# Rescheduling the GNN layer's turn plan: earlier attention slabs, later segment sums, and a hand-ordered TensorE tail for the last node blocks

A Trainium2 kernel in raw Bass, reviewed for correctness before it was run.

## The reference

~~~python
import numpy as np
import jax
import jax.numpy as jnp
def _softmax(x, axis=-1):
    return jax.nn.softmax(x, axis=axis)
def _gelu(x):
    return jax.nn.gelu(x, approximate=True)
def _silu(x):
    return jax.nn.silu(x)
def _sigmoid(x):
    return jax.nn.sigmoid(x)
def _layernorm(x, axis=-1, eps=1e-05):
    m = jnp.mean(x, axis=axis, keepdims=True)
    v = jnp.var(x, axis=axis, keepdims=True)
    return (x - m) / jnp.sqrt(v + eps)
def _scatter_add(tgt, idx, src, axis=0):
    return tgt.at[idx].add(src)
def _segment_sum(src, seg, n):
    return jax.ops.segment_sum(src, seg, n)
kernel_name = 'mk_gnn_resnorm_d1_gnn_r8_62d724'
def setup_inputs(seed: int=0):
    np.random.seed(seed)
    _w = jnp.asarray
    def _rec_inputs():
        import jax
        import jax.numpy as jnp
        _gk = jax.random.key(seed)
        x = -0.0003929 + 0.9999 * jax.random.normal(jax.random.fold_in(_gk, 1), (8192, 256), jnp.float32)
        src = jax.random.randint(jax.random.fold_in(_gk, 2), (131072,), 0, 8192, jnp.int32)
        dst = jax.random.randint(jax.random.fold_in(_gk, 3), (131072,), 0, 8192, jnp.int32)
        _o = jnp.argsort(dst, stable=True)
        src = src[_o]
        dst = dst[_o]
        edge_attr_64 = 8.74812e-05 + 1.00005 * jax.random.normal(jax.random.fold_in(_gk, 12), (131072, 64), jnp.float32)
        return (x, src, dst, edge_attr_64)
    x, src, dst, edge_attr_64 = _rec_inputs()
    def _L0_gnn_setup():
        import math
        import jax, jax.numpy as jnp
        import numpy as np
        N, C, E, ED, B, H = (8192, 256, 131072, 64, 256, 4)
        NPG = N // B
        BN_EPS = 1e-05
        def _bn(h, gamma, beta):
            return h * (gamma / jnp.sqrt(1.0 + BN_EPS)) + beta
        key = jax.random.key(seed)
        ks = jax.random.split(key, 16)
        g = lambda k, shape, fan: (jax.random.normal(k, shape) / np.sqrt(fan)).astype(jnp.float32)
        x = jax.random.normal(ks[0], (N, C), dtype=jnp.float32)
        edge_index = jax.random.randint(ks[1], (2, E), 0, N)
        edge_attr = jax.random.normal(ks[2], (E, ED), dtype=jnp.float32)
        batch = jnp.repeat(jnp.arange(B), NPG)
        return {'x': x, 'edge_attr': edge_attr, 'w_e': g(ks[3], (ED, C), ED), 'b_e': jnp.zeros((C,), jnp.float32), 'w1': g(ks[4], (C, C), C), 'b1': jnp.zeros((C,), jnp.float32), 'w2': g(ks[5], (C, C), C), 'b2': jnp.zeros((C,), jnp.float32), 'bn1_g': jnp.ones((C,), jnp.float32), 'bn1_b': jnp.zeros((C,), jnp.float32), 'in_w': g(ks[6], (3 * C, C), C), 'in_b': jnp.zeros((3 * C,), jnp.float32), 'out_w': g(ks[7], (C, C), C), 'out_b': jnp.zeros((C,), jnp.float32), 'bn2_g': jnp.ones((C,), jnp.float32), 'bn2_b': jnp.zeros((C,), jnp.float32), 'm_w1': g(ks[8], (C, 2 * C), C), 'm_b1': jnp.zeros((2 * C,), jnp.float32), 'm_w2': g(ks[9], (2 * C, C), 2 * C), 'm_b2': jnp.zeros((C,), jnp.float32), 'bn3_g': jnp.ones((C,), jnp.float32), 'bn3_b': jnp.zeros((C,), jnp.float32), 'edge_index': edge_index, 'batch': batch}
    _L0_gnn_all = _L0_gnn_setup()
    _L0_gnn_in = {k: v for k, v in _L0_gnn_all.items() if k in ('w_e', 'b_e', 'w1', 'b1', 'w2', 'b2', 'bn1_g', 'bn1_b', 'in_w', 'in_b', 'out_w', 'out_b', 'bn2_g', 'bn2_b', 'm_w1', 'm_b1', 'm_w2', 'm_b2', 'bn3_g', 'bn3_b')}
    del _L0_gnn_all
    return {'x': x, 'src': src, 'dst': dst, 'edge_attr_64': edge_attr_64, 'L0_gnn_w_e': _L0_gnn_in['w_e'], 'L0_gnn_b_e': _L0_gnn_in['b_e'], 'L0_gnn_w1': _L0_gnn_in['w1'], 'L0_gnn_b1': _L0_gnn_in['b1'], 'L0_gnn_w2': _L0_gnn_in['w2'], 'L0_gnn_b2': _L0_gnn_in['b2'], 'L0_gnn_bn1_g': _L0_gnn_in['bn1_g'], 'L0_gnn_bn1_b': _L0_gnn_in['bn1_b'], 'L0_gnn_in_w': _L0_gnn_in['in_w'], 'L0_gnn_in_b': _L0_gnn_in['in_b'], 'L0_gnn_out_w': _L0_gnn_in['out_w'], 'L0_gnn_out_b': _L0_gnn_in['out_b'], 'L0_gnn_bn2_g': _L0_gnn_in['bn2_g'], 'L0_gnn_bn2_b': _L0_gnn_in['bn2_b'], 'L0_gnn_m_w1': _L0_gnn_in['m_w1'], 'L0_gnn_m_b1': _L0_gnn_in['m_b1'], 'L0_gnn_m_w2': _L0_gnn_in['m_w2'], 'L0_gnn_m_b2': _L0_gnn_in['m_b2'], 'L0_gnn_bn3_g': _L0_gnn_in['bn3_g'], 'L0_gnn_bn3_b': _L0_gnn_in['bn3_b']}
def reference(x, src, dst, edge_attr_64, L0_gnn_w_e, L0_gnn_b_e, L0_gnn_w1, L0_gnn_b1, L0_gnn_w2, L0_gnn_b2, L0_gnn_bn1_g, L0_gnn_bn1_b, L0_gnn_in_w, L0_gnn_in_b, L0_gnn_out_w, L0_gnn_out_b, L0_gnn_bn2_g, L0_gnn_bn2_b, L0_gnn_m_w1, L0_gnn_m_b1, L0_gnn_m_w2, L0_gnn_m_b2, L0_gnn_bn3_g, L0_gnn_bn3_b):
    import jax
    import jax.numpy as jnp
    def _L0_gnn_ref(x, edge_attr, w_e, b_e, w1, b1, w2, b2, bn1_g, bn1_b, in_w, in_b, out_w, out_b, bn2_g, bn2_b, m_w1, m_b1, m_w2, m_b2, bn3_g, bn3_b, edge_index, batch):
        import math
        import jax, jax.numpy as jnp
        import numpy as np
        N, C, E, ED, B, H = (8192, 256, 131072, 64, 256, 4)
        NPG = N // B
        BN_EPS = 1e-05
        def _bn(h, gamma, beta):
            return h * (gamma / jnp.sqrt(1.0 + BN_EPS)) + beta
        src, dst = (edge_index[0], edge_index[1])
        ea = edge_attr @ w_e + b_e
        msg = jax.nn.relu(x[src] + ea)
        agg = jax.ops.segment_sum(msg, dst, num_segments=N)
        t = x + agg
        h_local = jax.nn.relu(t @ w1 + b1) @ w2 + b2
        h_local = _bn(h_local + x, bn1_g, bn1_b)
        hd = x.reshape(B, NPG, C)
        qkv = hd @ in_w.T + in_b
        q, k, v = jnp.split(qkv, 3, axis=-1)
        dh = C // H
        rs = lambda a: a.reshape(B, NPG, H, dh).transpose(0, 2, 1, 3)
        q, k, v = (rs(q), rs(k), rs(v))
        scores = jnp.einsum('bhqd,bhkd->bhqk', q, k) / np.sqrt(dh)
        attn = jax.nn.softmax(scores, axis=-1)
        o = jnp.einsum('bhqk,bhkd->bhqd', attn, v).transpose(0, 2, 1, 3).reshape(B, NPG, C)
        h_attn = (o @ out_w.T + out_b).reshape(N, C)
        h_attn = _bn(h_attn + x, bn2_g, bn2_b)
        out = h_local + h_attn
        out = out + (jax.nn.relu(out @ m_w1 + m_b1) @ m_w2 + m_b2)
        return _bn(out, bn3_g, bn3_b)
    edge_index = jnp.stack([src, dst])
    batch0 = jnp.zeros((8192,), jnp.int32)
    x = _layernorm(x + _L0_gnn_ref(x, edge_attr_64, L0_gnn_w_e, L0_gnn_b_e, L0_gnn_w1, L0_gnn_b1, L0_gnn_w2, L0_gnn_b2, L0_gnn_bn1_g, L0_gnn_bn1_b, L0_gnn_in_w, L0_gnn_in_b, L0_gnn_out_w, L0_gnn_out_b, L0_gnn_bn2_g, L0_gnn_bn2_b, L0_gnn_m_w1, L0_gnn_m_b1, L0_gnn_m_w2, L0_gnn_m_b2, L0_gnn_bn3_g, L0_gnn_bn3_b, edge_index, batch0), axis=-1)
    return x
_drawn_inputs = setup_inputs
def setup_inputs(seed=0):
    import zlib
    import numpy as np
    out = dict(_drawn_inputs(seed))
    spreads = {'L0_gnn_b_e': (0.0, 0.1),
     'L0_gnn_b1': (0.0, 0.724),
     'L0_gnn_b2': (0.0, 0.568),
     'L0_gnn_bn1_g': (1.0, 0.2),
     'L0_gnn_bn1_b': (0.0, 0.624),
     'L0_gnn_in_b': (0.0, 0.464),
     'L0_gnn_out_b': (0.0, 0.577),
     'L0_gnn_bn2_g': (1.0, 0.554),
     'L0_gnn_bn2_b': (0.0, 0.637),
     'L0_gnn_m_b1': (0.0, 0.8),
     'L0_gnn_m_b2': (0.0, 0.697),
     'L0_gnn_bn3_g': (1.0, 0.2),
     'L0_gnn_bn3_b': (0.0, 0.8)}
    factors = {}
    for name, (base, spread) in spreads.items():
        noise = np.random.default_rng([zlib.crc32(name.encode()), seed]).standard_normal(out[name].shape)
        drawn = base * np.exp(spread * noise) if base else spread * noise
        out[name] = jnp.asarray(drawn.astype(out[name].dtype))
    for name, factor in factors.items():
        out[name] = (out[name] * factor).astype(out[name].dtype)
    return out
~~~

## The kernel before

This version passed the check below.

Parts that the change does not touch are left out, as marked.

~~~python
from contextlib import ExitStack
import concourse.bass as bass
from concourse import mybir
fp32 = mybir.dt.float32
i32 = mybir.dt.int32
u8 = mybir.dt.uint8
ALU = mybir.AluOpType
ACT = mybir.ActivationFunctionType
AX = mybir.AxisListType
N, C, E, ED = 8192, 256, 131072, 64
H, NPG = 4, 32
DH = C // H
CC = C // 128
P = 128
TG = 8
GE = TG * P
NG = E // GE
PG = TG // 2
NP = NG * PG
IT = 32
GI = NG // IT
TI = GI * PG // 2
ND = NP // 2
NB = N // IT
NX = 7
NM = 8
NEA = 3
AHEAD = 3
SLACK = 1
BN_SCALE = 1.0 / (1.0 + 1e-5) ** 0.5
LN_EPS = 1e-5
PER = N // NG
SUB = 4
TS = TG // SUB
W = P // SUB
GW = 2 * NPG
FULL = 512
NJ = N // FULL
RB = FULL // P
V_INB, V_B1, V_B2, V_G1, V_A1, V_OB, V_G2, V_A2, V_MB1, V_MB2, V_G3, V_A3 = (
    0, 6, 8, 10, 12, 14, 16, 18, 20, 24, 26, 28)
NV = 30
NXT, NOT = 3, 2
ROWS, LOADED = 2 * P, 16
SP_ROWS, SP_TURNS, SP_LEAD = 9, 242, 9
ACT_ROWS, ACT_CYCLE, ACT_LEAD = 5, 50, 6
SCALE_TURN, FOLD_TURN, BIAS_TURN = 9, 11, 12
HEADS = {"q": (0, 1), "k": (2, 3), "sc": (4, 6), "soft": (5, 7), "v": (8, 9), "av": (11, 13)}
HEADS_EARLY = {"q": (0, 1), "k": (2, 3), "sc": (4, 5), "soft": (5, 6), "v": (7, 8), "av": (9, 10)}
def heads_base(J):
    return max(16 * J - 12, 12 * J)
BLOCKS = [(FULL * J, FULL) for J in range(12)] + [
    (6144 + 256 * n, 256) for n in range(6)] + [(7680 + 128 * n, 128) for n in range(4)]
NODES = {"w1": (0, 1), "B": (3, 5), "z": (4, 6), "m1": (7, 8, 9, 10), "m2": (11, 13),
         "T": (14, 15), "log": (15, 16), "y": (16, 17), "xn": (8, 9), "out": (17, 18)}
NODES_256 = {"w1": (0,), "B": (1,), "z": (2,), "m1": (2, 3), "m2": (4,), "T": (5,), "log": (6,),
             "y": (7,), "xn": (2,), "out": (8,)}
FIRST_256 = {12: 211, 13: 217, 14: 223, 15: 229, 16: 235, 17: 243}
NODES_128 = {
    18: {"w1": (247,), "B": (248,), "z": (249,), "m1": (249,), "m2": (250,), "T": (251,),
         "log": (252,), "y": (253,), "xn": (247,), "out": (254,)},
    19: {"w1": (250,), "B": (251,), "z": (252,), "m1": (252,), "m2": (253,), "T": (254,),
         "log": (255,), "y": (256,), "xn": (), "out": (257,)},
    20: {"w1": (254,), "B": (255,), "z": (256,), "m1": (256,), "m2": (257,), "T": (258,),
         "log": (259,), "y": (260,), "xn": (252,), "out": (261,)},
    21: {"w1": (256,), "B": (257,), "z": (258,), "m1": (258,), "m2": (259,), "T": (260,),
         "log": (260,), "y": (261,), "xn": (), "out": (262,)},
}
LASTB = 21
SUMS = {2 * n + 1: n for n in range(NG)}
TURNS = 264
CHUNKS = {"w1": CC, "B": CC, "m1": 2 * CC, "m2": CC}
def sp_turn(i):
    return 1 + i * SP_TURNS // (SP_ROWS * ROWS)
def act_turn(i):
    return 3 + i // ROWS * ACT_CYCLE + i % ROWS * (ACT_CYCLE - ACT_LEAD - 1) // ROWS
FETCHED = [2 * (sp_turn(ROWS * (n + 1) - 1) + SP_LEAD) + 1 for n in range(SP_ROWS)]
FETCHED += [2 * (act_turn(ROWS * (n + 1) - 1) + ACT_LEAD) for n in range(ACT_ROWS)]
GATHERED = [q for q in range(NP) if q not in FETCHED]
def uses(b, stage):
    w = BLOCKS[b][1]
    if stage == "T":
        return max(1, w // 256)
    return max(1, CHUNKS[stage] * w // FULL)
def before(b, stage):
    return sum(uses(n, stage) for n in range(b))
def chunks(b, stage, use):
    w = BLOCKS[b][1]
    per = CHUNKS[stage] // uses(b, stage)
    return [(per * use + n, slice(n * w, (n + 1) * w)) for n in range(per)]
def nodes_in(turn, stages):
    found = []
    for b in range(len(BLOCKS)):
        if b < 12:
            plan, base = NODES, 16 * b + 19
        elif b < 18:
            plan, base = NODES_256, FIRST_256[b]
        else:
            plan, base = NODES_128[b], 0
        found += [(b, s, n) for s in stages for n, at in enumerate(plan[s]) if base + at == turn]
    return found
def heads_in(turn, stages):
    found = []
    for J in range(NJ):
        plan = HEADS_EARLY if J < 3 else HEADS
        found += [(J, s, n) for s in stages for n, at in enumerate(plan[s])
                  if heads_base(J) + at == turn]
    return found
def covering(first, last):
    return max(b for b, (n0, w) in enumerate(BLOCKS) if n0 < last and n0 + w > first)
def stores_before(unit):
    return sum(2 if 256 * u >= 7680 else 1 for u in range(unit % 2, unit, 2))
class Kept:
    pass
def gnn_layer(nc, t, out):
    k = Kept()
    k.t, k.out = t, out
    k.sum_dram = nc.dram_tensor("sum_dram", (N, C), fp32, kind="Internal").ap()
    k.oT_dram = nc.dram_tensor("oT_dram", (IT, P, CC, NB), fp32, kind="Internal").ap()
    with ExitStack() as ctx:
        def sb(name, shape, dt=fp32):
            return ctx.enter_context(nc.sbuf_tensor(name, shape, dt))
        k.bank = [ctx.enter_context(nc.psum_tensor(f"bank{n}", [P, 512], fp32)) for n in range(8)]
        k.EA, k.G = k.bank[0:4], k.bank[4]
        k.X = k.bank[5:8]
        k.XA, k.XN, k.KB = k.X
        k.aggT = sb("aggT", [P, CC, N])
# ... lines 128 to 135 left out
        k.bad = sb("bad", [P, 1])
        k.srcs = sb("srcs", [P, NG * TG], i32)
        k.rel = sb("rel", [P, NG, TG])
        k.we = sb("we", [P, C])
        k.iwT, k.owT = sb("iwT", [P, CC, 3 * C]), sb("owT", [P, CC, C])
        k.w1, k.w2 = sb("w1", [P, CC, C]), sb("w2", [P, CC, C])
        k.m1, k.m2 = sb("m1", [P, CC, 2 * C]), sb("m2", [P, 4, C])
        k.xg = sb("xg", [P, NX, 2 * C])
        k.rows = sb("rows", [P, 3, 2 * C])
# ... lines 145 to 149 left out
        k.be_rows = k.agg
        k.xT = sb("xT", [P, NXT, CC, FULL])
        k.qT = sb("qT", [P, CC, FULL])
        k.kbd = sb("kbd", [P, CC, FULL // GW, 2, GW])
# ... lines 154 to 156 left out
        k.mx, k.sm, k.rs = sb("mx", [P, 2 * H]), sb("sm", [P, 2 * H]), sb("rs", [P, 2 * H])
        k.oT = sb("oT", [P, NOT, CC, FULL])
        k.h1, k.o = sb("h1", [P, CC, FULL]), sb("o", [P, CC, FULL])
        k.z, k.h2 = sb("z", [P, CC, FULL]), sb("h2", [P, 4, FULL])
        k.xn = sb("xn", [P, 2, 2, C])
        k.y = k.xn
        k.dst_g = k.h2[:, 0:2, :].rearrange("p c n -> p (c n)").bitcast(i32)
        k.dst_p = k.oT[:, 0, :, :].rearrange("p c (g t) -> p (c g) t", t=TG).bitcast(i32)
        k.gammas = k.xn[:, :, :, :].rearrange("p a b c -> p (a b) c")[:, 0:3, :]
        k.stats, k.mv = sb("stats", [P, 2, 2, 6]), sb("mv", [P, 2, 2, 2])
# ... lines 167 to 169 left out
def program(nc, k):
# ... lines 171 to 173 left out
    with ExitStack() as ctx:
        def sem(name):
            return ctx.enter_context(nc.semaphore(name))
# ... lines 177 to 213 left out
        x_blocks = t["x"].rearrange("(i b p) c -> i p b c", b=2, p=P)
        def cols(b):
            w = BLOCKS[b][1]
            at = 0 if w == FULL else b % 2 * 256
            return slice(at, at + w)
        def part(b):
            n0, w = BLOCKS[b]
            return n0 // FULL, slice(n0 % FULL, n0 % FULL + w)
        def rows(b, use):
            n0, w = BLOCKS[b]
            first = n0 % 256 // P
            return n0 // 256 + use, slice(first, first + min(w, 256) // P)
        def bank(b, stage):
            if b == LASTB:
                return EA[("w1", "B", "m1", "m2", "T").index(stage) % 4]
            return k.XA if b in (18, 20) else k.XN
        x_bytes = t["x"].rearrange("(a n) c -> a (n c)", a=1).bitcast(u8)
        row_bytes = k.rows[:, :, :].bitcast(u8)
        def row_buffer(n):
            return n % 2 if n < SP_ROWS else 2
        def load_rows(n, i, engine):
            at = (n % (P * LOADED // ROWS)) * (ROWS // LOADED) + i // LOADED
            col = n // (P * LOADED // ROWS) * LOADED
            _, of = nc.values_load_multi_w_load_instructions(
                k.of_rows[at:at + 1, col:col + LOADED], engines=(engine,), min_val=0,
                max_val=(N - 1) * 4 * C,
                skip_runtime_bounds_check_because="src holds numbers of rows of x")
            return of
        @block.sync
        def _(sp):
            of_row = [()]
            def fetch_row(n, i):
                if n == 0 and i == 0:
                    sp.wait_ge(s_row_at, 1)
                if n >= 2 and i == 0:
                    sp.wait_ge(s_seed, FETCHED[n - 2] + 1)
                if i % LOADED == 0:
# ... lines 251 to 255 left out
            def load_ea(n):
                if n >= NEA:
                    sp.wait_ge(s_prod, 2 * (n - NEA) + 2)
                sp.dma_start(ea[:, n % NEA, :], t["ea"][n, :, :]).then_inc(s_ea[n % NEA], 16)
            def load_xT(J):
                if J >= NXT:
                    last = covering((J - NXT) * FULL, (J - NXT + 1) * FULL)
                    sp.wait_ge(s_o, before(last + 1, "B"))
                for two in range(2):
                    sp.dma_start(k.xT[:, J % NXT, :, two * NB:(two + 1) * NB],
                                 t["xT"][2 * J + two, :, :, :]).then_inc(s_xT[J % NXT], 16)
            def preload(i):
                if i >= 2:
                    sp.wait_ge(s_pre[i % 2], 16 * (i // 2))
                sp.dma_start(aggT[:, :, i * NB:(i + 1) * NB],
                             t["xT"][i, :, :, :]).then_inc(s_pre[i % 2], 16)
            sp.dma_start(k.srcs[:, 0:8 * TG], t["srcs"][:, 0:8 * TG]).then_inc(s_src, 16)
            sp.dma_start(k.dst_g[:, :], t["dst_g"]).then_inc(s_dstg, 16)
            load_ea(0)
            sp.dma_start(k.of_rows[:, :], t["of_rows"]).then_inc(s_of_rows, 16)
            sp.dma_start(k.dst_p[:, :, :], t["dst_p"]).then_inc(s_dstp, 16)
            sp.dma_start(k.srcs[:, 8 * TG:], t["srcs"][:, 8 * TG:]).then_inc(s_src2, 16)
            load_ea(1)
            load_xT(0)
            for i in range(AHEAD):
                preload(i)
            for turn in range(TURNS):
                i, p = turn // TI, turn % TI
                if turn % 2 == 1 and turn // 2 + 2 < NG:
                    load_ea(turn // 2 + 2)
                if p == 3 and i + AHEAD < IT:
                    preload(i + AHEAD)
                if turn in (2, 12):
                    load_xT(1 if turn == 2 else 2)
                if turn % 16 == 13 and NXT <= (turn + 19) // 16 < NJ:
                    load_xT((turn + 19) // 16)
                for J, _, pair in heads_in(turn - 1, ("av",)):
                    sp.wait_ge(s_oc, 2 * J + pair + 1)
                    sp.dma_start(k.oT_dram[2 * J + pair, :, :, :],
                                 k.oT[:, J % NOT, :, pair * NB:(pair + 1) * NB]
                                 ).then_inc(s_ost[J % NOT], 16)
                for b, stage, use in nodes_in(turn, ("out", "xn")):
                    unit, sub = rows(b, use)
                    if stage == "out":
                        row = BLOCKS[b][0] + use * 256
                        count = (sub.stop - sub.start) * P
                        sp.wait_ge(s_y, before(b, "T") + use + 1)
                        sp.dma_start(k.out[row:row + count, :].rearrange("(b p) c -> p b c", p=P),
                                     k.y[:, unit % 2, sub, :]).then_inc(s_out[unit % 2], 16)
                    else:
                        if unit < 2:
                            sp.wait_ge(s_scaled, 1)
                        else:
                            sp.wait_ge(s_out[unit % 2], 16 * stores_before(unit))
                        sp.dma_start(k.xn[:, unit % 2, :, :], x_blocks[unit, :, :, :]
                                     ).then_inc(s_xn[unit % 2], 16)
                for row in range(SP_ROWS * ROWS):
                    if sp_turn(row) == turn:
                        fetch_row(row // ROWS, row % ROWS)
            def stored():
                for n in range(2):
                    sp.wait_ge(s_out[n], 16 * stores_before(IT + n))
                for n in range(NOT):
                    sp.wait_ge(s_ost[n], 16 * (IT // NOT))
            with sp.If(sp.value_load(k.bad_i[0:1, 0:1], min_val=0, max_val=1) > 0):
                stored()
# ... lines 322 to 325 left out
        def _(pool):
            nc.gpsimd.memset(ident[:, :], 0.0).then_inc(s_ident, 1)
            pool.wait_ge(s_ident, 1)
            nc.gpsimd.affine_select(out=ident[:, :], in_=ident[:, :], compare_op=ALU.not_equal,
                                    fill=1.0, base=0, pattern=[[-1, P]],
                                    channel_multiplier=1).then_inc(s_ident, 1)
            nc.gpsimd.iota(k.iota[:, :], [[1, W]], base=0, channel_multiplier=0,
                           allow_small_or_imprecise_dtypes=True).then_inc(s_ident, 1)
            nc.gpsimd.iota(k.even[:, :], [[1, 1]], base=0, channel_multiplier=PER,
                           allow_small_or_imprecise_dtypes=True).then_inc(s_ident, 1)
            for slot, q in enumerate(GATHERED):
                if slot == 0:
                    pool.wait_ge(s_src, 16)
                if q == 8 * PG:
                    pool.wait_ge(s_src2, 16)
                if slot >= NX - 1 and slot % 2 == 0:
                    pool.wait_ge(s_seed, GATHERED[slot - NX + 1] + 1)
                for n in range(2):
# ... lines 344 to 353 left out
        def _(act):
# ... lines 355 to 359 left out
            act.dma_start(k.gammas[:, :, :], t["gammas"]).then_inc(s_gam, 16)
            act.dma_start(k.owT[:, :, :], t["out_w"]).then_inc(s_ow, 16)
            act.dma_start(k.w1[:, :, :], t["w1"]).then_inc(s_w1, 16)
            act.dma_start(k.w2[:, :, :], t["w2"]).then_inc(s_w2, 16)
            act.dma_start(k.m1[:, :, :], t["m1"]).then_inc(s_m1, 16)
            act.dma_start(k.m2[:, :, :], t["m2"]).then_inc(s_m2, 16)
            of_row = [()]
            def fetch_row(n, i):
# ... lines 368 to 384 left out
            def attention(J, stage, n):
                X = k.XA
# ... lines 387 to 411 left out
                if stage == "av":
                    act.wait_ge(s_av, 2 * J + n + 1)
                    if J >= NOT and n == 0:
                        act.wait_ge(s_ost[J % NOT], 32 * (J // NOT))
                    nc.scalar.copy(k.oT[:, J % NOT, :, n * NB:(n + 1) * NB],
                                   X[:, :].rearrange("p (c n) -> p c n", c=CC)).then_inc(s_oc, 1)
            def node(b, stage, use):
                at = cols(b)
                if stage == "w1":
                    act.wait_ge(s_p1, before(b, "w1") + use + 1)
                    for c, of in chunks(b, "w1", use):
                        ins = nc.scalar.activation(k.h1[:, c, at], bank(b, "w1")[:, of], ACT.Relu,
                                                   bias=vecT[:, V_B1 + c:V_B1 + c + 1])
                    ins.then_inc(s_h1, 1)
                if stage == "z":
                    act.wait_ge(s_o, before(b, "B") + use + 1)
                    if b == 0 and use == 0:
                        act.wait_ge(s_bias, 1)
# ... lines 430 to 433 left out
                if stage == "m1":
                    act.wait_ge(s_p3, before(b, "m1") + use + 1)
                    for c, of in chunks(b, "m1", use):
                        ins = nc.scalar.activation(k.h2[:, c, at], bank(b, "m1")[:, of], ACT.Relu,
# ... lines 438 to 465 left out
        def _(dve):
# ... lines 467 to 477 left out
            X = k.XN
# ... lines 479 to 593 left out
            def add_agg(n):
# ... lines 595 to 607 left out
                for sub in range(SUB):
# ... lines 609 to 611 left out
                    nc.vector.tensor_tensor(window, sums[:, :, sub * W:(sub + 1) * W], window,
                                            ALU.add
                                            ).then_inc(s_added if sub == SUB - 1 else s_part, 1)
            def attention(J, stage, n):
                quarter = [slice(m * NPG, (m + 1) * NPG) for m in range(P // NPG)]
# ... lines 617 to 631 left out
                if stage == "soft":
# ... lines 633 to 646 left out
                    ins.then_inc(s_prob, 1)
            def node(b, stage, use):
                at = cols(b)
                J, of_slab = part(b)
                if stage == "B":
                    dve.wait_ge(s_p2, before(b, "B") + use + 1)
                    for c, of in chunks(b, "B", use):
                        ins = nc.vector.scalar_tensor_tensor(
# ... lines 655 to 657 left out
                if stage == "m2":
                    dve.wait_ge(s_p4, before(b, "m2") + use + 1)
                    if use == 0:
                        dve.wait_ge(s_z, before(b + 1, "B"))
                    for c, of in chunks(b, "m2", use):
                        ins = nc.vector.tensor_tensor(k.z[:, c, at], bank(b, "m2")[:, of],
# ... lines 664 to 727 left out
        def _(pe):
            def product(to, blocks, stationary, moving, start=True, stop=True, skip=False):
                for c in range(blocks):
                    ins = nc.tensor.matmul(to, stationary(c), moving(c),
# ... lines 732 to 734 left out
            X = k.XN
# ... lines 736 to 748 left out
            pe.wait_ge(s_we, 16)
            def products(d):
                n, h = d // 2, d % 2
                if h == 0:
# ... lines 753 to 762 left out
                ins.then_inc(s_prod, 1)
            def sum_group(n):
                pe.wait_ge(s_msg, PG * (n + 1))
                pe.wait_ge(s_oh, n + 1)
# ... lines 767 to 783 left out
            def weights(turn):
                if turn == FOLD_TURN:
# ... lines 786 to 788 left out
                    for b in range(CC):
                        ins = product(X[:, b:b + 1], CC,
                                      lambda c: k.owT[:, c, b * P:(b + 1) * P],
                                      lambda c: vecT[:, V_INB + 4 + c:V_INB + 5 + c])
                    ins.then_inc(s_fold, 1)
                if turn == BIAS_TURN:
                    pe.wait_ge(s_c0, 1)
                    pe.wait_ge(s_m1, 16)
                    for b in range(4):
                        ins = product(X[:, 4 + b:5 + b], CC,
                                      lambda c: k.m1[:, c, b * P:(b + 1) * P],
                                      lambda c: k.c0[:, c:c + 1])
                    ins.then_inc(s_mc, 1)
            def attention(J, stage, n):
                xT, XA = k.xT[:, J % NXT, :, :], k.XA
                if stage in ("q", "k"):
                    m = n if stage == "q" else 2 + n
                    if m == 0:
                        if J == 0:
                            pe.wait_ge(s_in, 16)
                        else:
                            pe.wait_ge(s_oc, 2 * J)
                        pe.wait_ge(s_xT[J % NXT], 32 * (J // NXT + 1))
                    else:
                        pe.wait_ge(s_qkc, 4 * J + m)
                    product(XA[:, :], CC, lambda c: k.iwT[:, c, m * P:(m + 1) * P],
                            lambda c: xT[:, c, :]).then_inc(s_qk, 1)
                if stage == "sc":
                    if n == 0:
                        pe.wait_ge(s_qkc, 4 * J + 4)
                    else:
                        pe.wait_ge(s_dif, 2 * J + n)
                    for r in range(2):
                        for c in range(CC):
                            for m in range(2):
                                two = 4 * n + 2 * r + m
                                col = r * C + c * P
                                ins = nc.tensor.matmul(
                                    XA[m * GW:(m + 1) * GW, col:col + P],
                                    k.qT[:, c, two * GW:(two + 1) * GW],
                                    k.kbd[:, c, two, :, :].rearrange("p h n -> p (h n)"),
                                    start=True, stop=True)
                    ins.then_inc(s_sc, 1)
                if stage == "v":
                    if n == 0:
                        pe.wait_ge(s_dif, 2 * J + 2)
                    else:
                        pe.wait_ge(s_vc, 2 * J + 1)
                    for b in range(2):
                        r = (2 * n + b) * P
                        ins = product(XA[:, b * C:(b + 1) * C], CC,
                                      lambda c: xT[:, c, r:r + P],
                                      lambda c: k.iwT[:, c, 2 * C:3 * C])
                    ins.then_inc(s_v, 1)
                if stage == "av":
                    if n == 0:
                        pe.wait_ge(s_vc, 2 * J + 2)
                    else:
                        pe.wait_ge(s_oc, 2 * J + 1)
                    pe.wait_ge(s_prob, 2 * J + n + 1)
                    for b in range(2):
                        for h in range(H):
                            at, col = DH * (h % 2), h // 2 * NB + b * P
                            ins = nc.tensor.matmul(XA[at:at + DH, col:col + P],
                                                   k.vn[:, 2 * n + b, h * DH:(h + 1) * DH],
                                                   k.probT[:, n, b * H + h, :],
                                                   start=True, stop=True)
                    ins.then_inc(s_av, 1)
            def node(b, stage, use):
                n0, w = BLOCKS[b]
                at, to = cols(b), bank(b, stage)
                J, of_slab = part(b)
                if stage == "w1":
                    if use:
                        pe.wait_ge(s_h1, before(b, "w1") + use)
                    else:
                        if b == 0:
                            pe.wait_ge(s_w1, 16)
                            pe.wait_ge(s_bias, 1)
                        elif b < 18:
                            pe.wait_ge(s_r, before(b, "T"))
                        elif b == 18:
                            pe.wait_ge(s_oc, 2 * NJ)
                        elif b < LASTB:
                            pe.wait_ge(s_r, before(b - 1, "T"))
                        pe.wait_ge(s_added, min((n0 + w) // PER + SLACK, NG))
                    for c, of in chunks(b, "w1", use):
                        ins = product(to[:, of], CC, lambda a: k.w1[:, a, c * P:(c + 1) * P],
                                      lambda a: aggT[:, a, n0:n0 + w])
                    ins.then_inc(s_p1, 1)
                if stage == "B":
                    early = b == LASTB
                    if use:
                        pe.wait_ge(s_o, before(b, "B") + use)
                    else:
                        pe.wait_ge(s_oc, (n0 + w + NB - 1) // NB)
                    if early:
                        for c, of in chunks(b, "B", use):
                            product(to[:, of], CC, lambda a: k.owT[:, a, c * P:(c + 1) * P],
                                    lambda a: k.oT[:, J % NOT, a, of_slab], start=c == 0,
                                    stop=False, skip=True)
                    if not use:
                        pe.wait_ge(s_h1, before(b + 1, "w1"))
                    for c, of in chunks(b, "B", use):
                        if not early:
                            product(to[:, of], CC, lambda a: k.owT[:, a, c * P:(c + 1) * P],
                                    lambda a: k.oT[:, J % NOT, a, of_slab], stop=False)
                        ins = product(to[:, of], CC, lambda a: k.w2[:, a, c * P:(c + 1) * P],
                                      lambda a: k.h1[:, a, at], start=False, skip=early)
                    ins.then_inc(s_p2, 1)
                if stage == "m1":
                    if use:
                        pe.wait_ge(s_h2, before(b, "m1") + use)
                    else:
                        pe.wait_ge(s_o, before(b + 1, "B"))
                    for c, of in chunks(b, "m1", use):
                        ins = product(to[:, of], CC, lambda a: k.m1[:, a, c * P:(c + 1) * P],
                                      lambda a: k.o[:, a, at])
                    ins.then_inc(s_p3, 1)
                if stage == "m2":
                    if use:
                        pe.wait_ge(s_yT, before(b, "m2") + use)
                    else:
                        pe.wait_ge(s_h2, before(b + 1, "m1"))
                    for c, of in chunks(b, "m2", use):
                        ins = product(to[:, of], 4, lambda a: k.m2[:, a, c * P:(c + 1) * P],
                                      lambda a: k.h2[:, a, at])
                    ins.then_inc(s_p4, 1)
                if stage == "T":
                    if use:
                        pe.wait_ge(s_r, before(b, "T") + use)
                    else:
                        pe.wait_ge(s_yT, before(b + 1, "m2"))
                    for n in range(min(w, 256) // P):
                        row = at.start + use * 256 + n * P
                        for c in range(CC):
                            ins = nc.tensor.transpose(to[:, n * C + c * P:n * C + (c + 1) * P],
                                                      k.z[:, c, row:row + P], ident[:, :])
                    ins.then_inc(s_t, 1)
            for turn in range(TURNS):
                if turn < ND:
                    products(turn)
                if turn - 1 in SUMS:
                    transpose_agg(SUMS[turn - 1])
                weights(turn)
                for J, stage, n in heads_in(turn, ("q", "k", "sc", "v", "av")):
                    attention(J, stage, n)
                for b, stage, use in nodes_in(turn, ("T", "m2", "m1", "B", "w1")):
                    node(b, stage, use)
                if turn in SUMS:
                    sum_group(SUMS[turn])
            with pe.If(pe.value_load(k.bad_i[0:1, 0:1], min_val=0, max_val=1) > 0):
                pe.wait_ge(s_go, 1)
                general_tensor(nc, k, g, pe)
class General:
    TILES, BLOCKS = E // P, N // P
    def __init__(self, sem):
        self.init, self.load, self.x, self.rows, self.store = (sem(n) for n in (
            "s_init", "s_tile_loaded", "s_x_rows_g", "s_sum_rows", "s_rows_stored"))
        self.below, self.we, self.dst, self.T, self.featT, self.prod = (sem(n) for n in (
            "s_below", "s_we_g", "s_dst_cast", "s_tile_transposed", "s_featT", "s_product"))
        self.msg, self.sum, self.new, self.chain, self.free = (sem(n) for n in (
            "s_msg", "s_summed", "s_rows_new", "s_general_chain", "s_tile_free"))
        self.turn, self.block, self.blockT, self.placed, self.wl = (sem(n) for n in (
            "s_general_turn", "s_block_loaded", "s_block_transposed", "s_block_placed",
            "s_we_rows"))
        self.nl, self.p1, self.h1, self.p2, self.o, self.z = (sem(n) for n in (
            "s_g_loaded", "s_g_w1", "s_g_h1", "s_g_w2", "s_g_out", "s_g_z"))
        self.p3, self.h2, self.p4, self.norm, self.y, self.out = (sem(n) for n in (
            "s_g_m1", "s_g_h2", "s_g_m2", "s_g_norm", "s_g_y", "s_g_stored"))
        self.log, self.root = sem("s_g_log"), sem("s_g_root")
    @staticmethod
    def buffers(k):
        b = Kept()
        rows = k.xg
        b.rows_x, b.rows_s, b.msg = rows[:, 0, 0:C], rows[:, 0, C:2 * C], rows[:, 1, 0:C]
        b.block_rows, b.we = rows[:, 1, C:2 * C], rows[:, 2, 0:C]
        b.same, b.same_low = rows[:, 2, C:C + P], rows[:, 2, C + P:C + 2 * P]
        b.below, b.feat, b.featT = rows[:, 3, 0:P], rows[:, 3, P:P + ED], rows[:, 3, 2 * P:3 * P]
        b.dst_f, b.to_f, b.earlier = (rows[:, 4, n:n + 1] for n in range(3))
        b.src_i, b.dst_i, b.to_i = (k.dst_g[:, n:n + 1] for n in range(3))
        return b
def general_sync(nc, k, g, sp):
    b, t = General.buffers(k), k.t
# ... lines 973 to 979 left out
    with sp.Fori(0, g.TILES) as n:
        sp.wait_ge(g.free, n + 1)
        for to, of in ((b.src_i, t["src"]), (b.dst_i, t["dst"])):
            sp.dma_start(to, of[bass.ds(n * P, P)].rearrange("(p a) -> p a", a=1)
                         ).then_inc(g.load, 16)
        sp.dma_start(b.feat, t["edge_attr"][bass.ds(n * P, P), :]).then_inc(g.load, 16)
# ... lines 986 to 991 left out
    with sp.Fori(0, IT) as j:
        sp.wait_ge(g.out, 16 * j + 16)
        sp.dma_start(k.xT[:, 0, :, 0:NB], t["xT"][bass.ds(j, 1), :, :, :].rearrange(
            "a p c n -> (a p) c n")).then_inc(g.nl, 16)
        sp.dma_start(k.oT[:, 0, :, 0:NB], k.oT_dram[bass.ds(j, 1), :, :, :].rearrange(
            "a p c n -> (a p) c n")).then_inc(g.nl, 16)
        sp.dma_start(k.xn[:, 0, :, :], x_blocks[bass.ds(j, 1), :, :, :].rearrange(
            "a p b c -> (a p) b c")).then_inc(g.nl, 16)
        sp.wait_ge(g.y, j + 1)
# ... lines 1001 to 1003 left out
def general_pool(nc, k, g, pool):
    b, t = General.buffers(k), k.t
    nc.gpsimd.memset(b.below, 1.0).then_inc(g.below, 1)
    pool.wait_ge(g.below, 1)
    nc.gpsimd.affine_select(out=b.below, in_=b.below, compare_op=ALU.is_gt, fill=0.0, base=0,
                            pattern=[[-1, P]], channel_multiplier=1).then_inc(g.below, 1)
    pool.wait_ge(g.init, 64)
    pool.sem_inc(g.free, 1)
    with pool.Fori(0, g.TILES) as n:
# ... lines 1013 to 1020 left out
        pool.indirect_dma_start(k.sum_dram[:, :], bass.IndirectOffsetOnAxis(b.to_i, 0),
                                b.rows_s, None, bounds_check=N - 1,
                                oob_is_err=False).then_inc(g.store, 16)
        pool.wait_ge(g.store, 16 * n + 16)
        pool.sem_inc(g.free, 1)
def general_scalar(nc, k, g, act):
    b, X = General.buffers(k), k.X
    with act.Fori(0, g.TILES) as n:
        act.wait_ge(g.T, n + 1)
        nc.scalar.copy(b.featT[0:ED, :], k.bank[0][0:ED, 0:P]).then_inc(g.featT, 1)
    with act.Fori(0, IT) as j:
        act.wait_ge(g.p1, j + 1)
# ... lines 1033 to 1047 left out
        nc.scalar.activation(k.logv[:, 0, :], k.mv[:, 0, :, 1], ACT.Ln, bias=k.eps[:, 0:1]
                             ).then_inc(g.log, 1)
        act.wait_ge(g.log, j + 1)
        nc.scalar.activation(k.root[:, 0, :], k.logv[:, 0, :], ACT.Exp, scale=-0.5).then_inc(g.root, 1)
def general_vector(nc, k, g, dve):
# ... lines 1053 to 1057 left out
    with dve.Fori(0, g.TILES) as n:
# ... lines 1059 to 1067 left out
        dve.wait_ge(g.chain, 4 * n + 2)
        nc.vector.tensor_reduce(b.earlier, b.same_low, AX.X, ALU.max).then_inc(g.chain, 1)
        dve.wait_ge(g.chain, 4 * n + 3)
        nc.vector.scalar_tensor_tensor(b.to_f, b.earlier, float(N), b.dst_f, ALU.mult, ALU.add
# ... lines 1072 to 1075 left out
        dve.wait_ge(g.x, 16 * n + 16)
        nc.vector.tensor_tensor(b.msg, bank[2][:, 0:C], b.rows_x, ALU.add).then_inc(g.msg, 1)
        dve.wait_ge(g.msg, 2 * n + 1)
        nc.vector.tensor_scalar(b.msg, b.msg, 0.0, None, ALU.max).then_inc(g.msg, 1)
        dve.wait_ge(g.sum, n + 1)
        dve.wait_ge(g.rows, 16 * n + 16)
        nc.vector.tensor_tensor(b.rows_s, bank[3][:, 0:C], b.rows_s, ALU.add).then_inc(g.new, 1)
    dve.sem_inc(g.placed, 1)
    with dve.Fori(0, g.BLOCKS) as n:
# ... lines 1085 to 1126 left out
def general_tensor(nc, k, g, pe):
# ... lines 1128 to 1130 left out
    with pe.Fori(0, g.TILES) as n:
        pe.wait_ge(g.dst, n + 1)
        nc.tensor.transpose(bank[1][:, 0:P], b.dst_f.to_broadcast([P, P]), ident[:, :])
        nc.tensor.transpose(bank[0][0:ED, 0:P], b.feat, ident[:, :]).then_inc(g.T, 1)
        pe.wait_ge(g.featT, n + 1)
        nc.tensor.matmul(bank[2][:, 0:C], b.featT, b.we, start=True, stop=True
                         ).then_inc(g.prod, 1)
        pe.wait_ge(g.msg, 2 * n + 2)
        nc.tensor.matmul(bank[3][:, 0:C], b.same, b.msg, start=True, stop=True).then_inc(g.sum, 1)
    with pe.Fori(0, g.BLOCKS) as n:
        pe.wait_ge(g.block, 16 * n + 16)
# ... lines 1142 to 1145 left out
        ins.then_inc(g.blockT, 1)
    def product(to, blocks, stationary, moving, start=True, stop=True):
        for c in range(blocks):
            ins = nc.tensor.matmul(to, stationary(c), moving(c), start=start and c == 0,
# ... lines 1150 to 1186 left out
def kernel(**inputs):
# ... lines 1188 to 1218 left out
    for name, a in laid.items():
        a = np.ascontiguousarray(a)
        arrays[f"in_{name}_dram"] = a
        t[name] = nc.dram_tensor(f"in_{name}_dram", a.shape, _mybir.dt.from_np(a.dtype),
                                 kind="ExternalInput").ap()
    out = nc.dram_tensor("out_0_dram", (N, C), fp32, kind="ExternalOutput").ap()
# ... lines 1225 to 1228 left out
~~~

## The change

The change shortens the critical path of the fused GNN layer by moving work between turns. Attention slabs start up to five turns earlier. Most segment sums are issued one turn later, behind the next edge products, so TensorE does not stall on fresh messages. From turn 254 on, the TensorE order is written out by hand, and blocks 20 and 21 run their `owT` product as a stage of its own, "A"; in block 21 it runs early, so that only the `w2` half is left once `h1` arrives.

~~~diff
--- before.py
+++ after.py
@@ -47,28 +47,30 @@
 SCALE_TURN, FOLD_TURN, BIAS_TURN = 9, 11, 12
 HEADS = {"q": (0, 1), "k": (2, 3), "sc": (4, 6), "soft": (5, 7), "v": (8, 9), "av": (11, 13)}
 HEADS_EARLY = {"q": (0, 1), "k": (2, 3), "sc": (4, 5), "soft": (5, 6), "v": (7, 8), "av": (9, 10)}
 def heads_base(J):
-    return max(16 * J - 12, 12 * J)
+    return max(16 * J - 17, 12 * J)
 BLOCKS = [(FULL * J, FULL) for J in range(12)] + [
     (6144 + 256 * n, 256) for n in range(6)] + [(7680 + 128 * n, 128) for n in range(4)]
 NODES = {"w1": (0, 1), "B": (3, 5), "z": (4, 6), "m1": (7, 8, 9, 10), "m2": (11, 13),
          "T": (14, 15), "log": (15, 16), "y": (16, 17), "xn": (8, 9), "out": (17, 18)}
 NODES_256 = {"w1": (0,), "B": (1,), "z": (2,), "m1": (2, 3), "m2": (4,), "T": (5,), "log": (6,),
              "y": (7,), "xn": (2,), "out": (8,)}
-FIRST_256 = {12: 211, 13: 217, 14: 223, 15: 229, 16: 235, 17: 243}
+FIRST_256 = {12: 212, 13: 218, 14: 224, 15: 230, 16: 236, 17: 243}
 NODES_128 = {
     18: {"w1": (247,), "B": (248,), "z": (249,), "m1": (249,), "m2": (250,), "T": (251,),
          "log": (252,), "y": (253,), "xn": (247,), "out": (254,)},
     19: {"w1": (250,), "B": (251,), "z": (252,), "m1": (252,), "m2": (253,), "T": (254,),
-         "log": (255,), "y": (256,), "xn": (), "out": (257,)},
-    20: {"w1": (254,), "B": (255,), "z": (256,), "m1": (256,), "m2": (257,), "T": (258,),
-         "log": (259,), "y": (260,), "xn": (252,), "out": (261,)},
-    21: {"w1": (256,), "B": (257,), "z": (258,), "m1": (258,), "m2": (259,), "T": (260,),
-         "log": (260,), "y": (261,), "xn": (), "out": (262,)},
+         "log": (256,), "y": (257,), "xn": (), "out": (258,)},
+    20: {"w1": (255,), "B": (256,), "z": (256,), "m1": (257,), "m2": (258,), "T": (260,),
+         "log": (260,), "y": (261,), "xn": (252,), "out": (262,)},
+    21: {"w1": (256,), "B": (257,), "z": (257,), "m1": (258,), "m2": (259,), "T": (260,),
+         "log": (260,), "y": (262,), "xn": (), "out": (263,)},
 }
+LAST_TURN = 254
 LASTB = 21
-SUMS = {2 * n + 1: n for n in range(NG)}
+CLOSE = NG - 14
+SUMS = {(2 * n + 2 if n < CLOSE else 2 * n + 1): n for n in range(NG)}
 TURNS = 264
 CHUNKS = {"w1": CC, "B": CC, "m1": 2 * CC, "m2": CC}
 def sp_turn(i):
     return 1 + i * SP_TURNS // (SP_ROWS * ROWS)
@@ -91,9 +93,9 @@
 def nodes_in(turn, stages):
     found = []
     for b in range(len(BLOCKS)):
         if b < 12:
-            plan, base = NODES, 16 * b + 19
+            plan, base = NODES, 16 * b + 20
         elif b < 18:
             plan, base = NODES_256, FIRST_256[b]
         else:
             plan, base = NODES_128[b], 0
@@ -286,10 +288,10 @@
                 if p == 3 and i + AHEAD < IT:
                     preload(i + AHEAD)
                 if turn in (2, 12):
                     load_xT(1 if turn == 2 else 2)
-                if turn % 16 == 13 and NXT <= (turn + 19) // 16 < NJ:
-                    load_xT((turn + 19) // 16)
+                if turn % 16 == 10 and NXT <= (turn + 22) // 16 < NJ:
+                    load_xT((turn + 22) // 16)
                 for J, _, pair in heads_in(turn - 1, ("av",)):
                     sp.wait_ge(s_oc, 2 * J + pair + 1)
                     sp.dma_start(k.oT_dram[2 * J + pair, :, :, :],
                                  k.oT[:, J % NOT, :, pair * NB:(pair + 1) * NB]
@@ -855,9 +857,9 @@
                                                    start=True, stop=True)
                     ins.then_inc(s_av, 1)
             def node(b, stage, use):
                 n0, w = BLOCKS[b]
-                at, to = cols(b), bank(b, stage)
+                at, to = cols(b), bank(b, "B" if stage == "A" else stage)
                 J, of_slab = part(b)
                 if stage == "w1":
                     if use:
                         pe.wait_ge(s_h1, before(b, "w1") + use)
@@ -875,20 +877,23 @@
                     for c, of in chunks(b, "w1", use):
                         ins = product(to[:, of], CC, lambda a: k.w1[:, a, c * P:(c + 1) * P],
                                       lambda a: aggT[:, a, n0:n0 + w])
                     ins.then_inc(s_p1, 1)
+                if stage == "A":
+                    pe.wait_ge(s_oc, 2 * NJ)
+                    if b < LASTB:
+                        pe.wait_ge(s_h1, before(b + 1, "w1"))
+                    for c, of in chunks(b, "B", use):
+                        product(bank(b, "B")[:, of], CC,
+                                lambda a: k.owT[:, a, c * P:(c + 1) * P],
+                                lambda a: k.oT[:, J % NOT, a, of_slab], start=c == 0,
+                                stop=False, skip=True)
                 if stage == "B":
-                    early = b == LASTB
+                    early = b >= 20
                     if use:
                         pe.wait_ge(s_o, before(b, "B") + use)
                     else:
                         pe.wait_ge(s_oc, (n0 + w + NB - 1) // NB)
-                    if early:
-                        for c, of in chunks(b, "B", use):
-                            product(to[:, of], CC, lambda a: k.owT[:, a, c * P:(c + 1) * P],
-                                    lambda a: k.oT[:, J % NOT, a, of_slab], start=c == 0,
-                                    stop=False, skip=True)
-                    if not use:
                         pe.wait_ge(s_h1, before(b + 1, "w1"))
                     for c, of in chunks(b, "B", use):
                         if not early:
                             product(to[:, of], CC, lambda a: k.owT[:, a, c * P:(c + 1) * P],
@@ -924,20 +929,39 @@
                         for c in range(CC):
                             ins = nc.tensor.transpose(to[:, n * C + c * P:n * C + (c + 1) * P],
                                                       k.z[:, c, row:row + P], ident[:, :])
                     ins.then_inc(s_t, 1)
-            for turn in range(TURNS):
-                if turn < ND:
-                    products(turn)
+            for turn in range(LAST_TURN):
+                products(turn)
+                if SUMS.get(turn, NG) < CLOSE:
+                    sum_group(SUMS[turn])
                 if turn - 1 in SUMS:
                     transpose_agg(SUMS[turn - 1])
                 weights(turn)
                 for J, stage, n in heads_in(turn, ("q", "k", "sc", "v", "av")):
                     attention(J, stage, n)
                 for b, stage, use in nodes_in(turn, ("T", "m2", "m1", "B", "w1")):
                     node(b, stage, use)
-                if turn in SUMS:
+                if SUMS.get(turn, 0) >= CLOSE:
                     sum_group(SUMS[turn])
+            products(ND - 2)
+            transpose_agg(NG - 2)
+            node(19, "T", 0)
+            products(ND - 1)
+            node(20, "w1", 0)
+            sum_group(NG - 1)
+            node(20, "A", 0)
+            transpose_agg(NG - 1)
+            node(20, "B", 0)
+            node(LASTB, "A", 0)
+            node(LASTB, "w1", 0)
+            node(20, "m1", 0)
+            node(LASTB, "B", 0)
+            node(LASTB, "m1", 0)
+            node(20, "m2", 0)
+            node(LASTB, "m2", 0)
+            node(20, "T", 0)
+            node(LASTB, "T", 0)
             with pe.If(pe.value_load(k.bad_i[0:1, 0:1], min_val=0, max_val=1) > 0):
                 pe.wait_ge(s_go, 1)
                 general_tensor(nc, k, g, pe)
 class General:
~~~

## The check

The check is the build for the chip, then a run in the instruction-level simulator with its race detector on. The run must end, and the outputs must be finite and agree with the reference within bounds. The ways it can end:

A. it passes
B. a data race: two accesses to the same memory (SBUF, PSUM or DRAM) that nothing orders, a PSUM bank conflict among them
C. a semaphore race: a wait that different increments can meet, or an increment or clear that is not ordered with a wait and can change what the wait sees
D. deadlock or hang: instructions wait on each other for ever, whether the build finds the cycle, the simulator stops, or the run times out
E. NaN or inf turns up in an output or on the way
F. wrong values: finite, but they differ from the reference by more than the check allows
G. a read of memory that was never written or still holds another tile's data, or an access out of bounds
H. the build refuses the kernel: no space, an operand or instruction that the hardware rules do not allow, or a check of the builder such as low-precision accumulation
I. the chip stops the program with an error

## The review, before the run

**Least trusted place: `heads_base` against the unchanged `HEADS` plan.**

The new base is `max(16 * J - 17, 12 * J)`. It gives J=0..5 the bases 0, 12, 24, 36, 48, 63. The old formula gave 0, 12, 24, 36, 52, 68.

`heads_in` uses `HEADS_EARLY` only for `J < 3`. That plan ends at offset 10, so a spacing of 12 suits it. J=3 uses `HEADS`, whose `"av": (11, 13)` ends at offset 13.
- J=3: `av` n=0 falls on turn 47 and n=1 on turn 49.
- J=4: `q` m=0 falls on turn 48 and m=1 on turn 49.

Slab 4 therefore opens before slab 3 has closed. In the old plan J=4 opened at turn 52.

On TensorE, `q` with m=0 and J=4 runs `pe.wait_ge(s_oc, 2 * J)`, a wait for 8. The visible increment of `s_oc` is ScalarE's copy in stage "av", one per `(J, n)`. Slabs 0, 1 and 2 give six, and `av` (3, 0) gives the seventh.

The eighth is the copy for (3, 1). It first waits `s_av >= 2*3 + 1 + 1 = 8`, which TensorE's own `av` (3, 1) supplies at turn 49. TensorE runs its stream in order and is stopped at turn 48. The wait can never be met. ScalarE, VectorE and the loads then run dry behind it.

The wait cannot simply be dropped. All these stages share bank XA, and slab 4's `q` would overwrite it.

Other neighbours are clear: J=2 ends at 34 before 36, and J=4 ends at 61 before 63. From J=5 the bases are 16 apart.

**Checked and found sound**
- `SUMS` keys are 2..228 even (n<114), then 229..255 odd. They do not collide. Each `transpose_agg(n)` follows its `sum_group(n)` and precedes the next sum; the switch is sum 113 at 228, transpose 113 at 229, sum 114 at the end of 229.
- `s_added` for w1: block b<12 needs group 8b+8, transposed at 16b+19, and w1 is at 16b+20. Block 16 needs group 116 (turn 234, w1 at 236). Block 19 needs group 124 (turn 250, transposed before the nodes). Block 20 needs group 126, transposed first in the tail.
- `oT` reuse: `av` of J is at 16J-6 or later, after block J-2's last B at 16J-7. For J=14, n=1 writes at 220, after B(13) reads that half at 219; n=0 writes the half that B(12) read at 213.
- `load_xT`: J=3 loads at turn 26 after B(0) at 25, and J=4 at turn 42 after B(1) at 41. Both keep the `s_o` wait.
- Tail coverage: the loop holds every TensorE node through m2(19) at 253. T(19) and blocks 20 and 21 are each listed once, as are products 254 and 255, sum 127, and transposes 126 and 127.
- Tail waits: following w1, A, B, m1, m2 and T through ScalarE and VectorE gives no cycle in the visible code.
- Accumulation in A then B: chunk 0 of A starts the bank. Chunk 1 does not start it, finds its written bits clear and overwrites, as the Trainium skill's PSUM page describes. B adds with `start=False`. In block 20, `s_h1` protects w1's result in XA before A overwrites it.
- Block 21's EA banks: `sum_group(127)` waits for all 512 messages first.

**Left open:** `products` now runs ahead of the preceding sum, so its own bank wait, which is not shown, matters. If it were missing, the race would show early, at turn 2. The placement of the VectorE and ScalarE sum stages is not shown either. Numerics are not changed in kind.

Chances: A 3%, B 3%, C 1%, D 90%, E 0.5%, F 1%, G 0.5%, H 0.5%, I 0.5%.

Forecast: D

## The result

The version deadlocked.

~~~text
DeadlockException: Deadlock detected!
simulate(): machine quiescent with 17 timeline(s) still parked — deadlock:
  core 0 I-12236: parked on SemWait { wait: SyncWait { sync_type: semaphore, id: 180, ant_name: Some("s_q_k"), wait_mode: sem_ge_imm, wait_value: Some(17), wait_reg: None }, receive_overhead_ns: 8 }
  core 0 I-12238: parked on DeviceAcquire { device: Engine { engine: Activation, component: WAIT_STAGE }, role: OTHER, parts: DeviceParts { mask: 65535, mode: 0 } }
  core 0 I-12240: parked on DeviceAcquire { device: Engine { engine: Activation, component: WAIT_STAGE }, role: OTHER, parts: DeviceParts { mask: 65535, mode: 0 } }
  core 0 I-12242: parked on DeviceAcquire { device: Engine { engine: Activation, component: WAIT_STAGE }, role: OTHER, parts: DeviceParts { mask: 65535, mode: 0 } }
  core 0 I-12244: parked on DeviceAcquire { device: Engine { engine: Activation, component: WAIT_STAGE }, role: OTHER, parts: DeviceParts { mask: 65535, mode: 0 } }
  core 0 I-12246: parked on DeviceAcquire { device: Engine { engine: Activation, component: WAIT_STAGE }, role: OTHER, parts: DeviceParts { mask: 65535, mode: 0 } }
  core 0 I-12248: parked on DeviceAcquire { device: Engine { engine: Activation, component: WAIT_STAGE }, role: OTHER, parts: DeviceParts { mask: 65535, mode: 0 } }
  core 0 I-12250: parked on DeviceAcquire { device: Engine { engine: Activation, component: WAIT_STAGE }, role: OTHER, parts: DeviceParts { mask: 65535, mode: 0 } }
  core 0 I-12252: parked on DeviceAcquire { device: Engine { engine: Activation, component: WAIT_STAGE }, role: OTHER, parts: DeviceParts { mask: 65535, mode: 0 } }
  core 0 I-12259: parked on DeviceAcquire { device: Engine { engine: Activation, component: ISSUE_QUEUE }, role: OTHER, parts: DeviceParts { mask: 65535, mode: 0 } }
  core 0 I-1621: parked on SemWait { wait: SyncWait { sync_type: semaphore, id: 190, ant_name: Some("s_attention_out_copied"), wait_mode: sem_ge_imm, wait_value: Some(8), wait_reg: None }, receive_overhead_ns: 0 }
  core 0 I-18589: parked on SemWait { wait: SyncWait { sync_type: semaphore, id: 171, ant_name: Some("s_agg_transposed"), wait_mode: sem_ge_imm, wait_value: Some(24), wait_reg: None }, receive_overhead_ns: 11 }
  core 0 I-25950: parked on SemWait { wait: SyncWait { sync_type: semaphore, id: 190, ant_name: Some("s_attention_out_copied"), wait_mode: sem_ge_imm, wait_value: Some(8), wait_reg: None }, receive_overhead_ns: 12 }
  core 0 I-8481: parked on SemWait { wait: SyncWait { sync_type: s
~~~

## The repair

A later version passed the same check. Against the failing version:

~~~diff
--- before.py
+++ after.py
@@ -42,19 +42,19 @@
 NV = 30
 NXT, NOT = 3, 2
 ROWS, LOADED = 2 * P, 16
 SP_ROWS, SP_TURNS, SP_LEAD = 9, 242, 9
 ACT_ROWS, ACT_CYCLE, ACT_LEAD = 5, 50, 6
 SCALE_TURN, FOLD_TURN, BIAS_TURN = 9, 11, 12
 HEADS = {"q": (0, 1), "k": (2, 3), "sc": (4, 6), "soft": (5, 7), "v": (8, 9), "av": (11, 13)}
 HEADS_EARLY = {"q": (0, 1), "k": (2, 3), "sc": (4, 5), "soft": (5, 6), "v": (7, 8), "av": (9, 10)}
 def heads_base(J):
-    return max(16 * J - 17, 12 * J)
+    return max(16 * J - 17, 12 * J if J < 3 else 14 * J - 6)
 BLOCKS = [(FULL * J, FULL) for J in range(12)] + [
     (6144 + 256 * n, 256) for n in range(6)] + [(7680 + 128 * n, 128) for n in range(4)]
 NODES = {"w1": (0, 1), "B": (3, 5), "z": (4, 6), "m1": (7, 8, 9, 10), "m2": (11, 13),
          "T": (14, 15), "log": (15, 16), "y": (16, 17), "xn": (8, 9), "out": (17, 18)}
 NODES_256 = {"w1": (0,), "B": (1,), "z": (2,), "m1": (2, 3), "m2": (4,), "T": (5,), "log": (6,),
              "y": (7,), "xn": (2,), "out": (8,)}
 FIRST_256 = {12: 212, 13: 218, 14: 224, 15: 230, 16: 236, 17: 243}
 NODES_128 = {
     18: {"w1": (247,), "B": (248,), "z": (249,), "m1": (249,), "m2": (250,), "T": (251,),
~~~

## Why

**The lines.** `heads_base` became `max(16 * J - 17, 12 * J)`. `heads_in` still gives `HEADS_EARLY` only to `J < 3`. `HEADS_EARLY` ends at offset 10. `HEADS` ends at offset 13, through `"av": (11, 13)`.

The bases of slabs 3 and 4 are 36 and 48.
- Slab 3: `av` n=0 falls on turn 47 and n=1 on turn 49.
- Slab 4: `q` m=0 falls on turn 48.

Before the change slab 4 opened at turn 52.

**Code order on TensorE.** `q` of slab 4 (turn 48) comes before `av` n=1 of slab 3 (turn 49). The earlier instruction waits with `pe.wait_ge(s_oc, 2 * J)`, that is for 8. `s_oc` rises once per "av" copy on ScalarE. Slabs 0 to 2 give six and slab 3 n=0 gives the seventh. The eighth is the copy of slab 3 n=1, which itself needs `act.wait_ge(s_av, 2 * J + n + 1)`, again 8. That increment comes from the later TensorE instruction, so the waiter stands in front of its own supplier.

**The tool's message.** The semaphores' definitions are left out, so names are matched by value and meaning.
- I-25950 waits for `s_attention_out_copied` 8. On TensorE the first visible wait for that value is `q` of slab 4. Block 3's "B" also waits for 8, but only at turn 71.
- I-1621 waits for the same value. It matches the sync engine's store of slab 3, pair 1: `sp.wait_ge(s_oc, 2 * J + pair + 1)` at its turn 50. That engine passed the wait for 7 at turn 48, so the count stands at 7.
- I-12236 waits for `s_q_k` 17, with Activation instructions parked behind it at WAIT_STAGE. Each slab raises `s_qk` four times, so the 17th is `q` m=0 of slab 4.
- I-18589 waits for `s_agg_transposed` 24. Counting one per group, that is group 23, summed at turn 48 and transposed at turn 49, which TensorE never reaches.

The third entry shows a second closed leg. If I-12236 is on ScalarE, as its neighbours suggest, ScalarE also has slab 4's "q" ahead of slab 3's last "av" copy. TensorE and the sync engine visibly read the same plan, and the parked waits suggest that ScalarE does too. Reordering TensorE alone would then leave ScalarE waiting for slab 4's product, while that product waits for a copy behind it on ScalarE.

**The repair.** The base becomes `max(16 * J - 17, 12 * J if J < 3 else 14 * J - 6)`. Slabs 3, 4, 5 and 6 get 36, 50, 64 and 79. Slab 3 ends at 49, slab 4 at 63 and slab 5 at 77, so each slab closes before the next opens, on every engine that follows this plan turn by turn. Slab 5 moves from 63 to 64, and slab 4 now ends at 63. From slab 6 on nothing changes.

This is a cure: the order in the streams now agrees with the waits, and no wait was dropped. It is the only line that differs, and the repaired version passed. The new `SUMS`, `NODES_128`, stage "A" and the hand-ordered tail therefore played no part.

**Not settled.** The ScalarE and VectorE turn loops are left out and the message is cut off, so the engines of the parked waits are inferred and the role of I-8481 is not known. Whether base 63 for slab 5 would also work next to slab 4 at 50 was not run.

## On a chip

The fault would hang a chip too. The code fixes the order of the waits, and the Trainium skill's page "TensorE: Matmul & The Clock Gate" says that MATMULs stay in program order (only LDWEIGHTS is pulled ahead) and that ScalarE's queue is strict FIFO, so neither engine can step past its wait. This was not run on a chip.

## The review in hindsight

The review was right in letter and cause. The step that decided it was evaluating the new base for each J and laying the results beside the plan that `heads_in` really selects: slab 3 on `HEADS`, with `av` at 47 and 49, against slab 4's `q` at 48. It then counted `s_oc` to seven and followed the eighth increment back to an instruction behind the waiter. The wait for 8 on `s_attention_out_copied` in the tool's output confirms that count.

One part is incomplete. The review has the copy of slab 3 n=1 waiting on `s_av`, with ScalarE merely running dry. The output shows a wait for `s_q_k` 17 with Activation instructions queued behind it. ScalarE most likely stood one step earlier, at slab 4's "q", so the cycle is closed there as well. ScalarE's turn loop is left out, so that order could not be read beforehand. The shared `heads_in` plan made it likely.

Its clearance of the tail, the `SUMS` keys and the `oT` reuse agrees with the passing run of the repaired version.

## What to carry to other kernels

When a start formula for pipelined stages is moved, evaluate it for every index, above all where a `max` switches arms or a different plan takes over. Compare each stage's last turn with the next stage's first turn. If consecutive stages share a bank under a wait for the previous one to drain, opening the next stage in an earlier turn than the previous one's last puts the waiter ahead of its supplier in an in-order stream; where the two turns are equal, the order inside the turn has to be checked. Check this on every engine that follows the shared plan, because reordering one of them may leave the cycle closed on another.
